# A change to a kernel

A Trainium2 kernel in Tile for eight cores. Each change is traced through the code before it is run; then its result is given, and at the end why.

## The reference

~~~python
import numpy as np
import jax
import jax.numpy as jnp
def _softmax(x, axis=-1):
    return jax.nn.softmax(x, axis=axis)
def _gelu(x):
    return jax.nn.gelu(x, approximate=True)
def _silu(x):
    return jax.nn.silu(x)
def _sigmoid(x):
    return jax.nn.sigmoid(x)
def _layernorm(x, axis=-1, eps=1e-05):
    m = jnp.mean(x, axis=axis, keepdims=True)
    v = jnp.var(x, axis=axis, keepdims=True)
    return (x - m) / jnp.sqrt(v + eps)
def _scatter_add(tgt, idx, src, axis=0):
    return tgt.at[idx].add(src)
def _segment_sum(src, seg, n):
    return jax.ops.segment_sum(src, seg, n)
kernel_name = 'mk_macaron_d1_jaxref_r8_d07b52'
def setup_float32(seed: int=0):
    np.random.seed(seed)
    _w = jnp.asarray
    def _L0_attn_setup():
        import jax, jax.numpy as jnp
        import numpy as np
        import math
        DIM = 128
        NUM_HEADS = 16
        BATCH = 2
        SEQ = 256
        def _get_attention_slopes(n):
            def pow2_slopes(n):
                start = 2 ** (-2 ** (-(math.log2(n) - 3)))
                return [start * start ** i for i in range(n)]
            if math.log2(n).is_integer():
                return pow2_slopes(n)
            c = 2 ** math.floor(math.log2(n))
            return pow2_slopes(c) + _get_attention_slopes(2 * c)[0::2][:n - c]
        key = jax.random.key(0)
        k1, k2, k3 = jax.random.split(key, 3)
        x = jax.random.normal(k1, (BATCH, SEQ, DIM), dtype=jnp.float32)
        w_qkv = jax.random.normal(k2, (DIM, 3 * DIM), dtype=jnp.float32) / np.sqrt(DIM)
        w_proj = jax.random.normal(k3, (DIM, DIM), dtype=jnp.float32) / np.sqrt(DIM)
        return {'x': x, 'w_qkv': w_qkv, 'w_proj': w_proj}
    _L0_attn_in = _L0_attn_setup()
    def _L0_ffn_setup():
        import jax, jax.numpy as jnp
        import numpy as np
        D_MODEL = 128
        HIDDEN = 256
        E_ROUTED = 14
        E_SHARED = 2
        TOP_K = 2
        EPS = 1e-09
        RMS_EPS = 1.1920929e-07
        def _ffn(xn, rw, W1, W2):
            ms = jnp.mean(xn * xn, axis=-1, keepdims=True)
            h = xn * jax.lax.rsqrt(ms + RMS_EPS) * rw
            return jax.nn.silu(h @ W1) @ W2
        key = jax.random.key(0)
        ks = jax.random.split(key, 9)
        B, T = (2, 128)
        x = jax.random.normal(ks[0], (B, T, D_MODEL), dtype=jnp.float32)
        router_w = jax.random.normal(ks[1], (D_MODEL, E_ROUTED), dtype=jnp.float32) * 0.006
        rms_w = jnp.ones((E_ROUTED, D_MODEL), dtype=jnp.float32)
        w1 = jax.random.normal(ks[2], (E_ROUTED, D_MODEL, HIDDEN), dtype=jnp.float32) * 0.02
        w2 = jax.random.normal(ks[3], (E_ROUTED, HIDDEN, D_MODEL), dtype=jnp.float32) * 0.02
        rms_w_s = jnp.ones((E_SHARED, D_MODEL), dtype=jnp.float32)
        w1_s = jax.random.normal(ks[4], (E_SHARED, D_MODEL, HIDDEN), dtype=jnp.float32) * 0.02
        w2_s = jax.random.normal(ks[5], (E_SHARED, HIDDEN, D_MODEL), dtype=jnp.float32) * 0.02
        return {'x': x, 'router_w': router_w, 'rms_w': rms_w, 'w1': w1, 'w2': w2, 'rms_w_s': rms_w_s, 'w1_s': w1_s, 'w2_s': w2_s}
    _L0_ffn_in = _L0_ffn_setup()
    _d = {'L0_attn_x': _L0_attn_in['x'], 'L0_attn_w_qkv': _L0_attn_in['w_qkv'], 'L0_attn_w_proj': _L0_attn_in['w_proj'], 'L0_ffn_router_w': _L0_ffn_in['router_w'], 'L0_ffn_rms_w': _L0_ffn_in['rms_w'], 'L0_ffn_w1': _L0_ffn_in['w1'], 'L0_ffn_w2': _L0_ffn_in['w2'], 'L0_ffn_rms_w_s': _L0_ffn_in['rms_w_s'], 'L0_ffn_w1_s': _L0_ffn_in['w1_s'], 'L0_ffn_w2_s': _L0_ffn_in['w2_s']}
    _x0 = _d['L0_attn_x']
    _d['L0_attn_x'] = jax.random.normal(jax.random.fold_in(jax.random.key(0), 1), (4, 1024, 128), dtype=_x0.dtype)
    del _x0
    return _d
def reference_float32(L0_attn_x, L0_attn_w_qkv, L0_attn_w_proj, L0_ffn_router_w, L0_ffn_rms_w, L0_ffn_w1, L0_ffn_w2, L0_ffn_rms_w_s, L0_ffn_w1_s, L0_ffn_w2_s):
    def _L0_attn_ref(x, w_qkv, w_proj):
        import jax, jax.numpy as jnp
        import numpy as np
        import math
        DIM = 128
        NUM_HEADS = 16
        BATCH = 2
        SEQ = 256
        def _get_attention_slopes(n):
            def pow2_slopes(n):
                start = 2 ** (-2 ** (-(math.log2(n) - 3)))
                return [start * start ** i for i in range(n)]
            if math.log2(n).is_integer():
                return pow2_slopes(n)
            c = 2 ** math.floor(math.log2(n))
            return pow2_slopes(c) + _get_attention_slopes(2 * c)[0::2][:n - c]
        B, N, D = x.shape
        H = NUM_HEADS
        Dh = D // H
        qkv = x @ w_qkv
        q, k, v = jnp.split(qkv, 3, axis=-1)
        split_heads = lambda t: t.reshape(B, N, H, Dh).transpose(0, 2, 1, 3)
        q, k, v = (split_heads(q), split_heads(k), split_heads(v))
        scale = Dh ** (-0.5)
        att = jnp.einsum('bhnd,bhmd->bhnm', q, k) * scale
        slopes = jnp.asarray(_get_attention_slopes(H), dtype=att.dtype)
        pos_bias = slopes[None, :, None, None] * jnp.arange(N, dtype=att.dtype)[None, None, None, :]
        att = att + pos_bias
        big_neg = jnp.finfo(att.dtype).min
        causal = jnp.tril(jnp.ones((N, N), dtype=bool))[None, None]
        att = jnp.where(causal, att, big_neg)
        att = jax.nn.softmax(att, axis=-1)
        out = jnp.einsum('bhnm,bhmd->bhnd', att, v)
        out = out.transpose(0, 2, 1, 3).reshape(B, N, D)
        return out @ w_proj
    def _L0_ffn_ref(x, router_w, rms_w, w1, w2, rms_w_s, w1_s, w2_s):
        import jax, jax.numpy as jnp
        import numpy as np
        D_MODEL = 128
        HIDDEN = 256
        E_ROUTED = 14
        E_SHARED = 2
        TOP_K = 2
        EPS = 1e-09
        RMS_EPS = 1.1920929e-07
        def _ffn(xn, rw, W1, W2):
            ms = jnp.mean(xn * xn, axis=-1, keepdims=True)
            h = xn * jax.lax.rsqrt(ms + RMS_EPS) * rw
            return jax.nn.silu(h @ W1) @ W2
        B, T, D = x.shape
        N = B * T
        xf = x.reshape(N, D)
        gates = jax.nn.softmax(xf @ router_w, axis=-1)
        top_v, top_i = jax.lax.top_k(gates, TOP_K)
        masked = jnp.zeros_like(gates).at[jnp.arange(N)[:, None], top_i].set(top_v)
        masked = masked / (masked.sum(axis=-1, keepdims=True) + EPS)
        routed = jax.vmap(lambda rw_, W1_, W2_: _ffn(xf, rw_, W1_, W2_))(rms_w, w1, w2)
        routed_out = jnp.einsum('end,ne->nd', routed, masked)
        shared = jax.vmap(lambda rw_, W1_, W2_: _ffn(xf, rw_, W1_, W2_))(rms_w_s, w1_s, w2_s).sum(0)
        return (routed_out + shared).reshape(B, T, D)
    x = L0_attn_x
    x = x + 0.5 * _L0_ffn_ref(_layernorm(x, axis=-1), L0_ffn_router_w, L0_ffn_rms_w, L0_ffn_w1, L0_ffn_w2, L0_ffn_rms_w_s, L0_ffn_w1_s, L0_ffn_w2_s)
    x = x + _L0_attn_ref(_layernorm(x, axis=-1), L0_attn_w_qkv, L0_attn_w_proj)
    x = x + 0.5 * _L0_ffn_ref(_layernorm(x, axis=-1), L0_ffn_router_w, L0_ffn_rms_w, L0_ffn_w1, L0_ffn_w2, L0_ffn_rms_w_s, L0_ffn_w1_s, L0_ffn_w2_s)
    return x
_drawn_inputs = setup_float32
def setup_float32(seed=0):
    import zlib
    import numpy as np
    out = dict(_drawn_inputs(seed))
    spreads = {'L0_ffn_rms_w': (1.0, 0.6), 'L0_ffn_rms_w_s': (1.0, 0.6)}
    factors = {}
    for name, (base, spread) in spreads.items():
        noise = np.random.default_rng([zlib.crc32(name.encode()), seed]).standard_normal(out[name].shape)
        drawn = base * np.exp(spread * noise) if base else spread * noise
        out[name] = jnp.asarray(drawn.astype(out[name].dtype))
    for name, factor in factors.items():
        out[name] = (out[name] * factor).astype(out[name].dtype)
    return out
def setup_inputs():
    return {k: jnp.asarray(v).astype(jnp.bfloat16) for k, v in setup_float32(0).items()}
def reference(**inputs):
    out = reference_float32(**{k: v.astype(jnp.float32) for k, v in inputs.items()})
    return jax.tree.map(lambda v: v.astype(jnp.bfloat16), out)
~~~

## The kernel

This version passes the check below. Lines that stand in the diff are not repeated here, as marked.

~~~python
import math
import ml_dtypes
import numpy as np
import concourse.bass as bass
from concourse import mybir
from concourse.libnrt import PhysicalAddress, get_dma_mask_from_physical, logical_to_physical_core_id
F32 = mybir.dt.float32
BF16 = mybir.dt.bfloat16
U32 = mybir.dt.uint32
ACT = mybir.ActivationFunctionType
ALU = mybir.AluOpType
AX = mybir.AxisListType
EPS = 1e-5
RMS_EPS = 1.1920929e-07
GATE_EPS = 1e-9
NODE = 128
CHIP = 8
H, DH = 16, 8
SCALE = DH ** -0.5
def input_shard_spec():
    return {"L0_attn_x": (("core_a", "core_b"), None, None)}
def _bf(a):
    return np.asarray(a, np.float32).astype(ml_dtypes.bfloat16)
def _split3(v):
    v = np.asarray(v, np.float64)
    hi = _bf(v).astype(np.float64)
    mid = _bf(v - hi).astype(np.float64)
    lo = _bf(v - hi - mid).astype(np.float64)
    return hi, mid, lo
def _tables():
    slopes = np.array([2.0 ** (-0.5 * (i + 1)) for i in range(H)]) / SCALE
    hi, mid, lo = _split3(slopes)
    kc = np.zeros((2, 128, 8, 2, 64), np.float32)
    qc = np.zeros((2, 128, 512), np.float32)
    mk = np.zeros((2, 128, 64), np.float32)
    sc = np.zeros((128, 8), np.float32)
    u = np.arange(512)
    for par in range(2):
        tok_own = 2 * u + par
        tok_peer = 2 * u + 1 - par
        for r in range(4):
            for s, tok in enumerate((tok_own, tok_peer)):
                t2 = tok.reshape(8, 64)
                for j in range(3):
                    kc[par, 32 * r + 8 + j, :, s, :] = 8 * (t2 // 8)
                    kc[par, 32 * r + 11 + j, :, s, :] = t2 % 8
            for j in range(2):
                qc[par, 32 * r + 14 + j] = 128 * (u // 64) + 64
        w = np.arange(64)
        ktok = np.concatenate([2 * w + par, 2 * w + 1 - par])
        qtok = 2 * w + par
        mk[par] = (ktok[:, None] <= qtok[None, :])
    for g in range(4):
        for r in range(4):
            h = 4 * g + r
            for j in range(2):
                sc[32 * r + 8 + 3 * j, g] = hi[h]
                sc[32 * r + 9 + 3 * j, g] = mid[h]
                sc[32 * r + 10 + 3 * j, g] = lo[h]
                sc[32 * r + 14 + j, 4 + g] = -(hi, mid)[j][h]
    return kc.reshape(2, 128, 1024), qc, mk, sc
def kernel(tc, ins, outs):
    nc = tc.nc
    x_in = ins["L0_attn_x"]
    out = outs[0]
    kc_np, qc_np, mk_np, sc_np = _tables()
    kc_d = nc.inline_tensor(_bf(kc_np), name="kc_tab")
    qc_d = nc.inline_tensor(_bf(qc_np), name="qc_tab")
    mk_d = nc.inline_tensor(_bf(mk_np), name="mk_tab")
    sc_d = nc.inline_tensor(sc_np, name="sc_tab")
    idf_d = nc.inline_tensor(np.eye(128, dtype=np.float32), name="idf_tab")
    idb_d = nc.inline_tensor(_bf(np.eye(128)), name="idb_tab")
    misc_np = np.zeros((128, 24), np.float32)
# ... lines 74 to 80 stand in the diff
        tc.sbuf_pool(name="big", bufs=1) as bp,
        tc.sbuf_pool(name="work", bufs=2) as wp,
# ... lines 83 to 91 stand in the diff
        nc.sync.dma_start(xt[:], xv[bass.ds(par, 1)].squeeze(0))
        rms_b = cp.tile([16, 128], BF16, name="rms_b")
        nc.scalar.dma_start(rms_b[0:2, :], ins["L0_ffn_rms_w_s"][:])
        nc.scalar.dma_start(rms_b[2:16, :], ins["L0_ffn_rms_w"][:])
        idb = cp.tile([128, 128], BF16, name="idb")
        nc.scalar.dma_start(idb[:], idb_d[:])
        w1 = bp.tile([128, 16, 256], BF16, name="w1")
        w2 = bp.tile([128, 16, 2, 128], BF16, name="w2")
        nc.scalar.dma_start(w1[:, 0:2], ins["L0_ffn_w1_s"][:].rearrange("e d f -> d e f"))
        misc = cp.tile([128, 24], F32, name="misc")
        nc.scalar.dma_start(misc[:], misc_d[:])
        idf = cp.tile([128, 128], F32, name="idf")
        nc.scalar.dma_start(idf[:], idf_d[:])
        nc.sync.dma_start(w1[:, 2:6], ins["L0_ffn_w1"][0:4].rearrange("e d f -> d e f"))
        rw_b = cp.tile([128, 14], BF16, name="rw_b")
        nc.scalar.dma_start(rw_b[:], ins["L0_ffn_router_w"][:])
        nc.scalar.dma_start(w2[:, 0:2], ins["L0_ffn_w2_s"][:].rearrange("e (p c) d -> p e c d", c=2))
        for a, b in ((4, 10), (10, 14)):
            nc.sync.dma_start(w1[:, 2 + a:2 + b], ins["L0_ffn_w1"][a:b].rearrange("e d f -> d e f"))
        for a, b in ((0, 4), (4, 10), (10, 14)):
            nc.sync.dma_start(w2[:, 2 + a:2 + b], ins["L0_ffn_w2"][a:b].rearrange("e (p c) d -> p e c d", c=2))
        wqkv = bp.tile([128, 3, 4, 4, 8], BF16, name="wqkv")
        nc.sync.dma_start(wqkv[:], ins["L0_attn_w_qkv"][:].rearrange("d (t g r k) -> d t g r k", t=3, g=4, r=4))
        wpj = bp.tile([128, 128], BF16, name="wpj")
        nc.sync.dma_start(wpj[:], ins["L0_attn_w_proj"][:])
        kc = bp.tile([128, 2, 512], BF16, name="kc")
        nc.sync.dma_start(kc[:], kc_d[:].rearrange("two p (s n) -> two p s n", s=2)[bass.ds(par, 1)].squeeze(0))
        qc = bp.tile([128, 512], BF16, name="qc")
        nc.sync.dma_start(qc[:], qc_d[:][bass.ds(par, 1)].squeeze(0))
        mk = cp.tile([128, 64], BF16, name="mk")
        nc.sync.dma_start(mk[:], mk_d[:][bass.ds(par, 1)].squeeze(0))
        sc = cp.tile([128, 8], F32, name="sc")
        nc.sync.dma_start(sc[:], sc_d[:])
        warm = cp.tile([128, 512], BF16, name="warm")
        nc.vector.memset(warm[:], 0.0)
# ... lines 127 to 135 stand in the diff
        wqa = bp.tile([128, 2, 4, 4, 32], BF16, name="wqa")
        vaug = bp.tile([128, 8, 16, 32], BF16, name="vaug")
        hown = bp.tile([128, 2, 256], BF16, name="hown")
        hpeer = bp.tile([128, 2, 256], BF16, name="hpeer")
        kaug = [bp.tile([128, 2, 512], BF16, name="kaug%d" % g) for g in range(4)]
        qaug = [bp.tile([128, 512], BF16, name="qaug%d" % g) for g in range(4)]
# ... lines 142 to 256 stand in the diff
                for e in range(2):
# ... lines 258 to 294 stand in the diff
        def engines(src, dst, n, skip=0):
            free = get_dma_mask_from_physical(src, dst)
            got = [e for e in range(16) if free >> e & 1][skip:skip + n]
            assert len(got) == n, (src, dst, free)
            return sum(1 << e for e in got)
        def send_peer(cc, s):
            for arm in tc.SwitchCoreId([mybir.EngineType.Pool], n=NODE):
                me = arm.pa.phys
                base = arm.logical - arm.logical % CHIP
                peer = phys(base + ((arm.logical % CHIP) ^ 1))
                pa = PhysicalAddress.from_phys(peer)
                cc.remote_dma(
                    hpeer[:, s], hown[:, s], remote_sem=cc.sems[s], pid=pa.pnc, routing_id=pa.rid,
                    dma_engine_mask=engines(me, peer, 8),
                )
            cc.wait_inc(cc.sems[s], 8, acquire=[hpeer[:, s]])
        def send_root(cc, s, fin):
            for arm in tc.SwitchCoreId([mybir.EngineType.Pool], n=NODE):
                me = arm.pa.phys
                rank = arm.logical % CHIP
                root = phys(arm.logical - rank)
                pa = PhysicalAddress.from_phys(root)
                for t in range(2):
                    cc.remote_dma(
                        obuf[:, 2 * s + t, rank // 2, rank % 2], fin[:, t], remote_sem=cc.sems[2 + s], pid=pa.pnc, routing_id=pa.rid,
                        dma_engine_mask=engines(me, root, 4, 4 * t),
                    )
                if rank == 0:
                    cc.wait_inc(cc.sems[2 + s], 64, acquire=[obuf[:, 2 * s:2 * s + 2]])
        def ho(s):
            return hown[:, s].rearrange("p (a n) -> p a n", a=4)
        def hp(s):
            return hpeer[:, s].rearrange("p (a n) -> p a n", a=4)
        def do_q(s, g):
            qp = pm.tile([128, 256], F32, name="qp", tag="m")
            nc.tensor.matmul(qp[:], wqa[:, 0, g].rearrange("d r k -> d (r k)"), hown[:, s], start=True, stop=True)
            nc.vector.scalar_tensor_tensor(qaug[g][:, 256 * s:256 * s + 256], qp[:], sc[:, g:g + 1], qc[:, 256 * s:256 * s + 256], ALU.add, ALU.add)
        def do_k(s, g):
            kp = pm.tile([128, 4, 2, 64], F32, name="kp", tag="m")
            wk = wqa[:, 1, g].rearrange("d r k -> d (r k)")
            nc.tensor.matmul(kp[:, :, 0], wk, ho(s), start=True, stop=True)
            nc.tensor.matmul(kp[:, :, 1], wk, hp(s), start=True, stop=True)
            nc.vector.scalar_tensor_tensor(kaug[g][:, s], kp[:].rearrange("p a b n -> p (a b n)"), sc[:, 4 + g:5 + g], kc[:, s], ALU.add, ALU.add)
        def do_v(s):
            wv = wqkv[:, 2].rearrange("d g r k -> d (g r k)")
            vp = pm.tile([128, 4, 16, 8], F32, name="vp", tag="m")
            for i, hx in enumerate((ho(s), hp(s))):
                for b in range(4):
                    nc.tensor.matmul(vp[64 * i:64 * i + 64, b].rearrange("p h k -> p (h k)"), hx[:, b], wv, start=True, stop=True, tile_position=(0, 64 * i))
            nc.vector.tensor_copy(vaug[:, 4 * s:4 * s + 4, :, 0:8].rearrange("p b h k -> p (b h) k"), vp[:].rearrange("p b h k -> p (b h) k"))
        def g_qk(s, gs, first_v=False):
            for n, g in enumerate(gs):
                if not (s and g < 0):
                    do_k(s, g)
                yield
                if first_v and n == 0:
                    do_v(s)
                    yield
        def g_q(s, gs):
            for g in gs:
                do_q(s, g)
                yield
        def s_units(s, gs):
            b = 4 * s
            units = []
            for g in gs:
                for rp in range(2):
                    if s:
                        units.append((rp, 512, [(g, 0, 0, 256, 0), (g, 1, 0, 256, 256)], False))
                        units.append((rp, 512, [(g, 2, 0, 256, 0), (g, 3, 0, 256, 256)], False))
                    units.append((rp, 512, [
                        (g, b, 0, 256, 192), (g, b + 3, 192, 64, 0), (g, b + 2, 128, 64, 64), (g, b + 1, 64, 64, 128),
                        (g, b + 2, 192, 64, 448)], True))
            for rp in range(2):
                units.append((rp, 256, [(gs[0], b + 1, 128, 128, 0), (gs[1], b + 1, 128, 128, 128)], False))
            return units
        def attention(hooks):
            units = []
            for s in range(2):
                for gs in ((0, 1), (2, 3)):
                    us = s_units(s, gs)
                    for n, u in enumerate(us):
                        units.append((s, gs, n, len(us), u))
            accs = {}
            done = {}
            seen = set()
# ... lines 381 to 389 stand in the diff
                        nc.tensor.matmul(
                            accs[(s, g)][32 * r:32 * r + 32, q0:q0 + w], vaug[:, kb, 4 * g + r], P[:, i, o:o + w],
                            start=(s, g, r) not in seen, stop=(n >= tot - 2),
                            tile_position=(0, 32 * r), skip_group_check=True,
                        )
                        seen.add((s, g, r))
# ... lines 396 to 405 stand in the diff
                    for j in range(2):
                        r = 2 * rp + j
                        ks = kaug[g][32 * r:32 * r + 16, kb // 4, 128 * (kb % 4):128 * (kb % 4) + 128]
                        nc.tensor.matmul(
                            S[:, j, o:o + w], ks, qaug[g][32 * r:32 * r + 16, 256 * s + q0:256 * s + q0 + w],
                            start=True, stop=True, tile_position=(32 * r, 0),
                        )
                P = pp_.tile([128, 2, 512], BF16, name="P")
                nc.scalar.activation(P[:, :, 0:wid], S[:, :, 0:wid], ACT.Exp, scale=SCALE)
                if masked:
# ... lines 416 to 444 stand in the diff
            pp = pm.tile([128, 2, 128], F32, name="pp", tag="m")
            for t in range(2):
                nc.tensor.matmul(pp[:, t], oT[:, t], wpj[:], start=True, stop=True)
            nc.vector.tensor_tensor(x2[:, 2 * s:2 * s + 2], pp[:], x1[:, 2 * s:2 * s + 2], ALU.add)
            yield
        def chain(*gens):
            for g in gens:
                yield from g
        nc.gpsimd.memset(obuf[:], 0.0)
        ov = out[:].rearrange("b (t p q) d -> p t b (q d)", t=4, q=2)
        ENG = {mybir.EngineType.Activation, mybir.EngineType.PE, mybir.EngineType.DVE}
# ... lines 456 to 586 stand in the diff
                    else:
                        lag = min(n - 6, 5)
                    while len(held) > lag:
                        flush(held.pop(0))
                    if n < 8:
                        next(f, None)
                while held:
                    flush(held.pop(0))
            for s in range(2):
                send_root(cc, s, fin[s])
                for t in range(2 * s, 2 * s + 2):
                    nc.sync.dma_start(ov[:, t], obuf[:, t].rearrange("p b q d -> p b (q d)"))
~~~

## The check

Each version is built for the chip and then run in the instruction-level simulator with its race detector on. The run must end, and the outputs must be finite and agree with the reference within bounds. A version can fail by a data race, a semaphore race, a deadlock, NaN or inf, wrong values, a read of memory that it has not written, or a refusal by the build. The simulator fills memory that was never written with NaN and refuses most reads of bytes that still belong to an earlier tile. Tile gives a tile its slot at its first write; tiles of one tag take their slots in the order in which the code first writes them, while other ready work may be reordered; a deadlock over slots is found when the kernel is built. The race detector takes semaphore waits and drains, with what follows from them, as order. Queue order serves between TensorE's matmuls and transposes, except in the row-tile case below; on another engine it does not order a compute instruction's write after an earlier compute instruction's read, whatever the distance. It also counts as data races, when nothing orders them, two engines on one PSUM bank and 32-partition quadrant, reads included; two matmuls from different row tiles of one tiling mode into one bank and quadrant; and two Pool instructions in which different Q7 cores both read or both write the same 16 partitions, the cores being counted from each operand's start partition. A wait on an engine's compute instruction covers its earlier compute instructions. Most reads of SBUF or PSUM bytes last written under another tensor's name are refused, padding included.

## Change 1, to the kernel above

~~~diff
--- before.py
+++ after.py
@@ -74,7 +74,7 @@
     misc_np[:, 0:14] = np.arange(14)[None, :]
     misc_np[:, 16:20] = -0.5
     misc_d = nc.inline_tensor(misc_np, name="misc_tab")
-    gd = [nc.dram_tensor("gates_dram%d" % s, [14, 256], BF16) for s in range(4)]
+    gd = [nc.dram_tensor("gates_dram%d" % s, [14, n], BF16) for s, n in enumerate((512, 256, 256))]
     par = nc.sync.partition_id() % 2
     with (
         tc.sbuf_pool(name="const", bufs=1) as cp,
@@ -83,9 +83,9 @@
         tc.sbuf_pool(name="abuf", bufs=14) as ap_,
         tc.sbuf_pool(name="gbuf", bufs=4) as gp_,
         tc.sbuf_pool(name="pbuf", bufs=6) as pp_,
-        tc.psum_pool(name="pz", bufs=2) as pz,
-        tc.psum_pool(name="pacc", bufs=2) as pacc,
-        tc.psum_pool(name="pm", bufs=2) as pm,
+        tc.psum_pool(name="pz", bufs=3) as pz,
+        tc.psum_pool(name="pacc", bufs=1) as pacc,
+        tc.psum_pool(name="pm", bufs=1) as pm,
     ):
         xt = bp.tile([128, 4, 128], BF16, name="xt")
         xv = x_in[0].rearrange("(t p two) d -> two p t d", two=2, p=128)
@@ -127,9 +127,10 @@
         tl = cp.tile([128, 8], F32, name="tl")
         nc.vector.memset(tl[:], 0.0)
         nc.scalar.activation(tl[:], tl[:], ACT.Silu)
-        for _ in range(14):
-            wz = pz.tile([128, 512], F32, name="wz", tag="z")
-            nc.tensor.matmul(wz[:], warm[:, 0:128], warm[:], start=True, stop=True)
+        def warmup(n):
+            for _ in range(n):
+                wz = pz.tile([128, 512], F32, name="wz", tag="z")
+                nc.tensor.matmul(wz[:], warm[:, 0:128], warm[:], start=True, stop=True)
         rw32 = cp.tile([128, 14], F32, name="rw32")
         rmsT = cp.tile([128, 16], F32, name="rmsT")
         w1s = bp.tile([128, 16, 256], BF16, name="w1s")
@@ -142,115 +143,116 @@
         x1 = bp.tile([128, 4, 128], F32, name="x1")
         x2 = bp.tile([128, 4, 128], F32, name="x2")
         obuf = bp.tile([128, 4, 4, 2, 128], BF16, name="obuf")
-        neg = misc[:, 16:18]
         def prep_w1(e, eng):
             eng.tensor_scalar(w1s[:, e], w1[:, e], rmsT[:, e:e + 1], None, ALU.mult)
-        def ln_stats(src, s):
-            mv = wp.tile([128, 2, 2], F32, name="mv")
-            st = wp.tile([128, 2, 6], F32, name="st")
-            for t in range(2):
-                nc.vector.bn_stats(st[:, t], src[:, 2 * s + t])
-            for t in range(2):
+        def ln_stats(src, n):
+            mv = wp.tile([128, n, 2], F32, name="mv%d" % n)
+            st = wp.tile([128, n, 6], F32, name="st%d" % n)
+            for t in range(n):
+                nc.vector.bn_stats(st[:, t], src[:, t])
+            for t in range(n):
                 nc.vector.bn_aggr(mv[:, t], st[:, t])
             return mv
         class Pre:
             pass
-        def g_norm(p, src, s):
-            mv = ln_stats(src, s)
-            ab = wp.tile([128, 2, 2], F32, name="ab")
+        def g_norm(p, src, n, h32_eng):
+            mv = ln_stats(src, n)
+            ab = wp.tile([128, 2, n], F32, name="ab%d" % n)
             nc.vector.tensor_scalar(ab[:, 1], mv[:, :, 1], 1.0 + RMS_EPS, RMS_EPS * EPS, ALU.mult, ALU.add)
-            pw = wp.tile([128, 2, 2], F32, name="pw")
-            nc.gpsimd.tensor_tensor(pw[:, 1], ab[:, 1], neg, ALU.pow)
+            pw = wp.tile([128, 2, n], F32, name="pw%d" % n)
+            nc.gpsimd.tensor_tensor(pw[:, 1], ab[:, 1], misc[:, 16:16 + n], ALU.pow)
             nc.vector.tensor_scalar(ab[:, 0], mv[:, :, 1], EPS, None, ALU.add)
-            nc.gpsimd.tensor_tensor(pw[:, 0], ab[:, 0], neg, ALU.pow)
-            yield
-            xs = wp.tile([128, 2, 128], F32, name="xs")
-            tp = pm.tile([128, 2, 128], F32, name="tp", tag="m")
-            for t in range(2):
-                nc.vector.tensor_scalar(xs[:, t], src[:, 2 * s + t], mv[:, t, 0:1], pw[:, 1, t:t + 1], ALU.subtract, ALU.mult)
+            nc.gpsimd.tensor_tensor(pw[:, 0], ab[:, 0], misc[:, 16:16 + n], ALU.pow)
+            yield
+            xs = wp.tile([128, n, 128], F32, name="xs%d" % n)
+            tp = pm.tile([128, n, 128], F32, name="tp%d" % n, tag="m")
+            for t in range(n):
+                nc.vector.tensor_scalar(xs[:, t], src[:, t], mv[:, t, 0:1], pw[:, 1, t:t + 1], ALU.subtract, ALU.mult)
                 nc.tensor.transpose(tp[:, t], xs[:, t], idf[:])
-            yield
-            p.h16 = wp.tile([128, 256], BF16, name="h16")
-            nc.vector.tensor_copy(p.h16[:], tp[:])
-            yield
-            p.h32 = wp.tile([128, 256], F32, name="h32")
-            nc.vector.tensor_copy(p.h32[:], tp[:])
-            p.ir = wp.tile([128, 2], F32, name="ir")
+            h16 = wp.tile([128, 128 * n], BF16, name="h16_%d" % n)
+            p.h16 = [h16[:, 256 * i:256 * i + 256] for i in range(n // 2)]
+            tpf = tp[:].rearrange("p t n -> p (t n)")
+            for i in range(n // 2):
+                nc.vector.tensor_copy(p.h16[i], tpf[:, 256 * i:256 * i + 256])
+            p.h32 = wp.tile([128, 128 * n], F32, name="h32_%d" % n)
+            if h32_eng is nc.scalar:
+                nc.scalar.activation(p.h32[:], tpf, ACT.Copy)
+            else:
+                nc.vector.tensor_copy(p.h32[:], tpf)
+            p.ir = wp.tile([128, n], F32, name="ir%d" % n)
             nc.vector.tensor_tensor(p.ir[:], pw[:, 0], ab[:, 1], ALU.mult)
             nc.vector.tensor_tensor(p.ir[:], p.ir[:], pw[:, 1], ALU.mult)
-        def g_gates(p, dram):
-            lp = pm.tile([128, 2, 14], F32, name="lp", tag="m")
-            for t in range(2):
+        def g_gates(p, n, dram):
+            W = lambda shape, dt, name: wp.tile(shape, dt, name="%s_%d" % (name, n))
+            lp = pm.tile([128, n, 14], F32, name="lp%d" % n, tag="m")
+            for t in range(n):
                 nc.tensor.matmul(lp[:, t], p.h32[:, 128 * t:128 * t + 128], rw32[:], start=True, stop=True)
-            lg = wp.tile([128, 2, 14], F32, name="lg")
-            nc.vector.tensor_tensor(lg[:], lp[:], p.ir[:].unsqueeze(2).to_broadcast([128, 2, 14]), ALU.mult)
-            m8 = wp.tile([128, 2, 8], F32, name="m8")
-            i8 = wp.tile([128, 2, 8], U32, name="i8")
-            for t in range(2):
+            lg = W([128, n, 14], F32, "lg")
+            nc.vector.tensor_tensor(lg[:], lp[:], p.ir[:].unsqueeze(2).to_broadcast([128, n, 14]), ALU.mult)
+            m8 = W([128, n, 8], F32, "m8")
+            i8 = W([128, n, 8], U32, "i8")
+            for t in range(n):
                 nc.vector.max(m8[:, t], lg[:, t])
-            ee = wp.tile([128, 2, 2, 14], F32, name="ee")
-            d = wp.tile([128, 2, 14], F32, name="d")
-            nc.vector.tensor_tensor(d[:], lg[:], m8[:, :, 0:1].to_broadcast([128, 2, 14]), ALU.subtract)
-            for t in range(2):
+            ee = W([128, n, 2, 14], F32, "ee")
+            d = W([128, n, 14], F32, "d")
+            nc.vector.tensor_tensor(d[:], lg[:], m8[:, :, 0:1].to_broadcast([128, n, 14]), ALU.subtract)
+            for t in range(n):
                 nc.vector.max_index(i8[:, t], m8[:, t], lg[:, t])
-            idx = wp.tile([128, 2, 2], F32, name="idx")
+            yield
+            th = W([128, n, 14], F32, "th")
+            nc.scalar.activation(th[:], d[:], ACT.Tanh, scale=0.5)
+            idx = W([128, n, 2], F32, "idx")
             nc.vector.tensor_copy(idx[:], i8[:, :, 0:2])
-            io = misc[:, 0:14].unsqueeze(1).to_broadcast([128, 2, 14])
-            o1 = wp.tile([128, 2, 14], F32, name="o1")
-            o2 = wp.tile([128, 2, 14], F32, name="o2")
-            nc.vector.tensor_tensor(o1[:], io, idx[:, :, 0:1].to_broadcast([128, 2, 14]), ALU.is_equal)
-            nc.vector.tensor_tensor(o2[:], io, idx[:, :, 1:2].to_broadcast([128, 2, 14]), ALU.is_equal)
+            io = misc[:, 0:14].unsqueeze(1).to_broadcast([128, n, 14])
+            o1 = W([128, n, 14], F32, "o1")
+            o2 = W([128, n, 14], F32, "o2")
+            nc.vector.tensor_tensor(o1[:], io, idx[:, :, 0:1].to_broadcast([128, n, 14]), ALU.is_equal)
+            nc.vector.tensor_tensor(o2[:], io, idx[:, :, 1:2].to_broadcast([128, n, 14]), ALU.is_equal)
+            yield
+            nc.vector.tensor_scalar(th[:], th[:], -1.0, 1.0, ALU.mult, ALU.add)
             nc.vector.tensor_tensor(o1[:], o1[:], o2[:], ALU.add)
-            yield
-            th = wp.tile([128, 2, 14], F32, name="th")
-            nc.scalar.activation(th[:], d[:], ACT.Tanh, scale=0.5)
-            yield
-            nc.vector.tensor_scalar(th[:], th[:], -1.0, 1.0, ALU.mult, ALU.add)
-            rc = wp.tile([128, 2, 14], F32, name="rc")
+            rc = W([128, n, 14], F32, "rc")
             nc.vector.reciprocal(rc[:], th[:])
-            nc.vector.tensor_scalar(ee[:, 0], rc[:], 2.0, -1.0, ALU.mult, ALU.add)
-            nc.vector.tensor_tensor(ee[:, 1], ee[:, 0], o1[:], ALU.mult)
-            sm = wp.tile([128, 2, 2], F32, name="sm")
+            nc.vector.tensor_scalar(ee[:, :, 0], rc[:], 2.0, -1.0, ALU.mult, ALU.add)
+            nc.vector.tensor_tensor(ee[:, :, 1], ee[:, :, 0], o1[:], ALU.mult)
+            sm = W([128, n, 2], F32, "sm")
             nc.vector.tensor_reduce(sm[:], ee[:], AX.X, ALU.add)
-            dn = wp.tile([128, 2], F32, name="dn")
-            nc.vector.scalar_tensor_tensor(dn[:], sm[:, 0], GATE_EPS, sm[:, 1], ALU.mult, ALU.add)
+            dn = W([128, n], F32, "dn")
+            nc.vector.scalar_tensor_tensor(dn[:], sm[:, :, 0], GATE_EPS, sm[:, :, 1], ALU.mult, ALU.add)
             nc.vector.reciprocal(dn[:], dn[:])
-            if dram is None:
-                nc.vector.tensor_scalar(dn[:], dn[:], 0.5, None, ALU.mult)
-            p.gt = wp.tile([128, 2, 14], F32, name="gt")
-            nc.vector.tensor_tensor(p.gt[:], ee[:, 1], dn[:].unsqueeze(2).to_broadcast([128, 2, 14]), ALU.mult)
-            if dram is None:
-                return
-            gp = pm.tile([14, 2, 128], F32, name="gp", tag="m")
-            for t in range(2):
-                nc.tensor.transpose(gp[:, t], p.gt[:, t], idf[:])
-            yield
-            gT = wp.tile([14, 256], BF16, name="gT")
+            gt = W([128, n, 14], F32, "gt")
+            nc.vector.tensor_tensor(gt[:], ee[:, :, 1], dn[:].unsqueeze(2).to_broadcast([128, n, 14]), ALU.mult)
+            gp = pm.tile([14, n, 128], F32, name="gp%d" % n, tag="m")
+            for t in range(n):
+                nc.tensor.transpose(gp[:, t], gt[:, t], idf[:])
+            gT = W([14, 128 * n], BF16, "gT")
             nc.vector.tensor_copy(gT[:], gp[:])
             nc.sync.dma_start(dram[:], gT[:])
-            p.G = wp.tile([128, 14, 256], BF16, name="G")
-            nc.sync.dma_start(p.G[:, 0:6], dram[0:6].partition_broadcast(128))
-            nc.sync.dma_start(p.G[:, 6:14], dram[6:14].partition_broadcast(128))
+            G = W([128, n // 2, 14, 256], BF16, "G")
+            for i in range(n // 2):
+                nc.sync.dma_start(G[:, i, 0:6], dram[0:6, 256 * i:256 * i + 256].partition_broadcast(128))
+                nc.sync.dma_start(G[:, i, 6:14], dram[6:14, 256 * i:256 * i + 256].partition_broadcast(128))
+            p.G = [G[:, i] for i in range(n // 2)]
         def run(*gens):
             for g in gens:
                 for _ in g:
                     pass
         def new_y():
-            return pacc.tile([128, 2, 128], F32, name="y", tag="acc")
-        def u_z(k, p):
+            return pacc.tile([128, 2, 2, 128], F32, name="y", tag="acc")
+        def u_z(k, h16):
             z = pz.tile([128, 2, 2, 256], F32, name="z", tag="z")
             for e in range(2):
                 for c in range(2):
-                    nc.tensor.matmul(z[:, e, c], w1s[:, 2 * k + e, c::2], p.h16[:], start=True, stop=True)
+                    nc.tensor.matmul(z[:, e, c], w1s[:, 2 * k + e, c::2], h16, start=True, stop=True)
             a = ap_.tile([128, 2, 2, 256], BF16, name="a")
             nc.scalar.activation(a[:], z[:], ACT.Silu)
             return a
-        def u_gate(k, p, a):
+        def u_gate(k, G, a, eng):
             if k == 0:
                 return a
             a2 = gp_.tile([128, 2, 2, 256], BF16, name="a2")
-            gv = p.G[:, 2 * k - 2:2 * k].unsqueeze(2).to_broadcast([128, 2, 2, 256])
-            nc.vector.tensor_tensor(a2[:], a[:], gv, ALU.mult)
+            gv = G[:, 2 * k - 2:2 * k].unsqueeze(2).to_broadcast([128, 2, 2, 256])
+            eng.tensor_tensor(a2[:], a[:], gv, ALU.mult)
             return a2
         def u_y(k, a, y):
             for t in range(2):
@@ -258,37 +260,21 @@
                     for c in range(2):
                         nc.tensor.matmul(
                             y[:, t], a[:, e, c, 128 * t:128 * t + 128], w2[:, 2 * k + e, c],
-                            start=(k == 0 and t == 0 and e == 0 and c == 0), stop=(k == 7 and e == 1 and c == 1),
+                            start=(k == 0 and e == 0 and c == 0), stop=(k == 7 and e == 1 and c == 1),
                             skip_group_check=True,
                         )
-        def u_post(k, a, p, dst):
-            ye = pacc.tile([128, 2, 2, 128], F32, name="ye", tag="acc")
-            for t in range(2):
-                for e in range(2):
-                    for c in range(2):
-                        nc.tensor.matmul(
-                            ye[:, t, e], a[:, e, c, 128 * t:128 * t + 128], w2[:, 2 * k + e, c],
-                            start=(t == 0 and e == 0 and c == 0), stop=(c == 1), skip_group_check=True,
-                        )
-            return ye
-        def u_acc(k, ye, p, dst):
-            for t in range(2):
-                for e in range(2):
-                    g = 2 * k - 2 + e
-                    nc.vector.scalar_tensor_tensor(dst[:, t], ye[:, t, e], p.gt[:, t, g:g + 1], dst[:, t], ALU.mult, ALU.add)
         def g_attn_h(s):
-            mv = ln_stats(x1, s)
+            mv = ln_stats(x1[:, 2 * s:2 * s + 2], 2)
             va = wp.tile([128, 2], F32, name="va")
             nc.vector.tensor_scalar(va[:], mv[:, :, 1], EPS, None, ALU.add)
             rs = wp.tile([128, 2], F32, name="rs")
-            nc.gpsimd.tensor_tensor(rs[:], va[:], neg, ALU.pow)
+            nc.gpsimd.tensor_tensor(rs[:], va[:], misc[:, 16:18], ALU.pow)
             yield
             hn = wp.tile([128, 2, 128], BF16, name="hn")
             tp = pm.tile([128, 256], BF16, name="tpb", tag="m")
             for t in range(2):
                 nc.vector.tensor_scalar(hn[:, t], x1[:, 2 * s + t], mv[:, t, 0:1], rs[:, t:t + 1], ALU.subtract, ALU.mult)
                 nc.tensor.transpose(tp[:, 128 * t:128 * t + 128], hn[:, t], idb[:])
-            yield
             nc.vector.tensor_copy(hown[:, s], tp[:])
         def phys(logical):
             return logical_to_physical_core_id(logical, 0, trn_type="TRN2")
@@ -381,9 +367,10 @@
             pend = []
             def pv(item):
                 s, gs, n, tot, (rp, wid, pieces, masked), P = item
-                for g in gs:
-                    if (s, g) not in accs:
-                        accs[(s, g)] = pacc.tile([128, 256], F32, name="acc", tag="acc")
+                if (s, gs[0]) not in accs:
+                    pair = pacc.tile([128, 2, 256], F32, name="acc", tag="acc")
+                    for n2, g in enumerate(gs):
+                        accs[(s, g)] = pair[:, n2]
                 for g, kb, q0, w, o in pieces:
                     for i in range(2):
                         r = 2 * rp + i
@@ -396,10 +383,9 @@
                 if n == tot - 1:
                     for g in gs:
                         ab = wp.tile([128, 256], BF16, name="accs%d" % g)
-                        nc.vector.tensor_copy(ab[:], accs[(s, g)][:])
+                        nc.vector.tensor_copy(ab[:], accs[(s, g)])
                         done[(s, g)] = ab
             for i, (s, gs, n, tot, u) in enumerate(units):
-                hooks(i, done)
                 rp, wid, pieces, masked = u
                 S = pz.tile([128, 2, 512], F32, name="S", tag="z")
                 for g, kb, q0, w, o in pieces:
@@ -416,29 +402,26 @@
                     v = P[:, :, 0:256].rearrange("p i (a n) -> p i a n", a=4)
                     nc.vector.tensor_tensor(v, v, mk[:].unsqueeze(1).unsqueeze(1).to_broadcast([128, 2, 4, 64]), ALU.mult)
                 pend.append((s, gs, n, tot, u, P))
-                if len(pend) > 2:
+                hooks(i, done)
+                if len(pend) > 3:
                     pv(pend.pop(0))
             while pend:
                 pv(pend.pop(0))
             return done
         def g_out(s, done):
-            tps = []
+            tp = pm.tile([128, 2, 16, 32], BF16, name="otp", tag="m")
             for t in range(2):
-                tp = pm.tile([128, 16, 32], BF16, name="otp", tag="m")
                 for g in range(4):
-                    nc.tensor.transpose(tp[:, 4 * g:4 * g + 4].rearrange("p r k -> p (r k)"), done[(s, g)][:, 128 * t:128 * t + 128], idb[:])
-                tps.append(tp)
-            os_ = []
-            for t in range(2):
-                rec = wp.tile([128, 16, 1], F32, name="rec")
-                nc.vector.reciprocal(rec[:], tps[t][:, :, 8:9])
-                o_ = wp.tile([128, 16, 8], BF16, name="o_")
-                nc.vector.tensor_tensor(o_[:], tps[t][:, :, 0:8], rec[:].to_broadcast([128, 16, 8]), ALU.mult)
-                os_.append(o_)
+                    nc.tensor.transpose(tp[:, t, 4 * g:4 * g + 4].rearrange("p r k -> p (r k)"), done[(s, g)][:, 128 * t:128 * t + 128], idb[:])
+            rec = wp.tile([128, 2, 16, 1], F32, name="rec")
+            nc.vector.reciprocal(rec[:], tp[:, :, :, 8:9])
+            o_ = wp.tile([128, 2, 16, 8], BF16, name="o_")
+            nc.vector.tensor_tensor(o_[:], tp[:, :, :, 0:8], rec[:].to_broadcast([128, 2, 16, 8]), ALU.mult)
+            os_ = [o_[:, 0], o_[:, 1]]
             yield
             tq = pm.tile([128, 2, 128], BF16, name="tq", tag="m")
             for t in range(2):
-                nc.tensor.transpose(tq[:, t], os_[t][:].rearrange("p h k -> p (h k)"), idb[:])
+                nc.tensor.transpose(tq[:, t], os_[t].rearrange("p h k -> p (h k)"), idb[:])
             oT = wp.tile([128, 2, 128], BF16, name="oT")
             nc.vector.tensor_copy(oT[:], tq[:])
             yield
@@ -456,131 +439,106 @@
         with tc.collective(
             replica_groups=[list(range(8))], shared_outs=[hpeer[:], obuf[:]], sems=4,
         ) as cc:
-            PA, PB = Pre(), Pre()
+            p = Pre()
             with tc.manual_schedule(engines=ENG):
+                warmup(8)
                 rmp = pm.tile([128, 16], BF16, name="rmp", tag="m")
                 nc.tensor.transpose(rmp[:], rms_b[:], idb[0:16, 0:16])
+                warmup(5)
                 nc.vector.tensor_copy(rmsT[:], rmp[:])
-                nA, nB = g_norm(PA, xt, 0), g_norm(PB, xt, 1)
-                next(nA)
-                prep_w1(0, nc.vector)
-                prep_w1(1, nc.vector)
-                next(nB)
-                next(nA)
-                next(nA)
+                for e in range(4):
+                    nc.scalar.activation(w1s[:, e], w1[:, e], ACT.Copy, scale=rmsT[:, e:e + 1])
+                nn = g_norm(p, xt, 4, nc.scalar)
+                next(nn)
+                run(nn)
                 a = {}
-                a[0] = u_z(0, PA)
-                run(nA)
-                prep_w1(2, nc.vector)
-                prep_w1(3, nc.vector)
+                seq = [(s, k) for s in range(2) for k in range(8)]
+                def z_next():
+                    s, k = seq[len(a)]
+                    a[(s, k)] = u_z(k, p.h16[s])
+                z_next()
                 nc.vector.tensor_copy(rw32[:], rw_b[:])
-                a[1] = u_z(1, PA)
-                gA = g_gates(PA, None)
-                next(gA)
-                next(nB)
-                prep_w1(4, nc.vector)
-                prep_w1(5, nc.vector)
-                a[2] = u_z(2, PA)
-                next(gA)
-                next(nB)
-                run(nB)
-                prep_w1(6, nc.vector)
-                prep_w1(7, nc.vector)
+                gg = g_gates(p, 4, gd[0])
+                next(gg)
+                z_next()
+                for e in range(4, 8):
+                    prep_w1(e, nc.vector)
                 for e in range(8, 16):
                     prep_w1(e, nc.gpsimd)
-                y = new_y()
-                u_y(0, a[0], y)
-                a[3] = u_z(3, PA)
-                run(gA)
-                nc.vector.scalar_tensor_tensor(x1[:, 0:2], y[:], 0.5, xt[:, 0:2], ALU.mult, ALU.add)
-                ye = {1: u_post(1, a[1], PA, None)}
-                u_acc(1, ye[1], PA, x1[:, 0:2])
-                a[4] = u_z(4, PA)
-                gB = g_gates(PB, gd[1])
-                next(gB)
-                ye[2] = u_post(2, a[2], PA, None)
-                u_acc(2, ye[2], PA, x1[:, 0:2])
-                a[5] = u_z(5, PA)
-                next(gB)
-                ye[3] = u_post(3, a[3], PA, None)
-                a[6] = u_z(6, PA)
-                next(gB)
-                u_acc(3, ye[3], PA, x1[:, 0:2])
-                run(gB)
-                ye[4] = u_post(4, a[4], PA, None)
-                u_acc(4, ye[4], PA, x1[:, 0:2])
-                a[7] = u_z(7, PA)
-                b = {}
-                for k in (5, 6, 7):
-                    ye[k] = u_post(k, a[k], PA, None)
-                    u_acc(k, ye[k], PA, x1[:, 0:2])
-                    b[k - 5] = u_z(k - 5, PB)
+                next(gg)
+                z_next()
+                run(gg)
+                y = [None, None]
+                def y_one(s, k):
+                    if k == 0:
+                        y[s] = yy[:, s]
+                    eng = nc.vector
+                    u_y(k, u_gate(k, None if k == 0 else p.G[s], a[(s, k)], eng), y[s])
+                yy = new_y()
+                z_next()
+                y_one(0, 0)
+                while len(a) < 10:
+                    z_next()
+                y_one(1, 0)
+                for k in range(1, 8):
+                    y_one(0, k)
+                    if len(a) < 16:
+                        z_next()
                 nc.gpsimd.memset(wqa[:], 0.0)
                 for t in range(2):
                     nc.gpsimd.tensor_copy(wqa[:, t, :, :, 0:8], wqkv[:, t])
                 hA = g_attn_h(0)
+                nc.vector.scalar_tensor_tensor(x1[:, 0:2], y[0], 0.5, xt[:, 0:2], ALU.mult, ALU.add)
+                y_one(1, 1)
                 next(hA)
-                y = new_y()
-                u_y(0, b[0], y)
-                b[3] = u_z(3, PB)
-                next(hA)
+                y_one(1, 2)
                 run(hA)
-                b[4] = u_z(4, PB)
+                y_one(1, 3)
             send_peer(cc, 0)
             with tc.manual_schedule(engines=ENG):
                 nc.gpsimd.memset(vaug[:], 1.0)
-                for k in range(1, 4):
-                    u_y(k, u_gate(k, PB, b[k]), y)
-                    if k + 4 < 8:
-                        b[k + 4] = u_z(k + 4, PB)
-                    do_q(0, k - 1)
-                do_q(0, 3)
+                for k in range(4, 8):
+                    y_one(1, k)
+                    do_q(0, k - 4)
+                nc.vector.scalar_tensor_tensor(x1[:, 2:4], y[1], 0.5, xt[:, 2:4], ALU.mult, ALU.add)
+                hB = g_attn_h(1)
+                next(hB)
                 do_k(0, 0)
-                u_y(4, u_gate(4, PB, b[4]), y)
+                run(hB)
                 do_v(0)
-                u_y(5, u_gate(5, PB, b[5]), y)
                 do_k(0, 1)
-                for k in range(6, 8):
-                    u_y(k, u_gate(k, PB, b[k]), y)
-                nc.vector.scalar_tensor_tensor(x1[:, 2:4], y[:], 0.5, xt[:, 2:4], ALU.mult, ALU.add)
-                run(g_attn_h(1))
             send_peer(cc, 1)
             with tc.manual_schedule(engines=ENG):
                 p0, p1 = Pre(), Pre()
-                todo = {}
                 state = {}
                 def hooks(i, done):
-                    if i == 1:
-                        do_k(0, 2)
-                    elif i == 2:
-                        do_k(0, 3)
-                    elif 5 <= i < 9:
-                        do_q(1, i - 5)
-                    elif i == 9:
+                    if i < 2:
+                        do_k(0, 2 + i)
+                    elif 3 <= i < 7:
+                        do_q(1, i - 3)
+                    elif i == 8:
                         do_v(1)
-                    elif 10 <= i < 14:
-                        do_k(1, i - 10)
-                    elif i == 15:
-                        state["f"] = chain(g_out(0, done), g_norm(p0, x2, 0), iter([None]), g_gates(p0, gd[2]))
+                    elif 9 <= i < 13:
+                        do_k(1, i - 9)
+                    elif i == 16:
+                        state["f"] = chain(g_out(0, done), g_norm(p0, x2[:, 0:2], 2, nc.vector), iter([None]), g_gates(p0, 2, gd[1]))
                     if "f" in state:
                         next(state["f"], None)
                 done = attention(hooks)
                 run(state["f"])
-                f = chain(g_out(1, done), g_norm(p1, x2, 1), g_gates(p1, gd[3]))
+                f = chain(g_out(1, done), g_norm(p1, x2[:, 2:4], 2, nc.vector), g_gates(p1, 2, gd[2]))
                 fin = [wp.tile([128, 2, 128], BF16, name="fin") for _ in range(2)]
-                seq = [(0, k) for k in range(8)] + [(1, k) for k in range(8)]
-                ys = [None, None]
+                y2 = new_y()
                 P2 = (p0, p1)
                 held = []
                 def flush(item):
-                    s, k, a = item
-                    if ys[s] is None:
-                        ys[s] = new_y()
-                    u_y(k, u_gate(k, P2[s], a), ys[s])
+                    s, k, a_ = item
+                    G = None if k == 0 else P2[s].G[0]
+                    u_y(k, u_gate(k, G, a_, nc.vector), y2[:, s])
                     if k == 7:
-                        nc.vector.scalar_tensor_tensor(fin[s][:], ys[s][:], 0.5, x2[:, 2 * s:2 * s + 2], ALU.mult, ALU.add)
+                        nc.vector.scalar_tensor_tensor(fin[s][:], y2[:, s], 0.5, x2[:, 2 * s:2 * s + 2], ALU.mult, ALU.add)
                 for n, (s, k) in enumerate(seq):
-                    held.append((s, k, u_z(k, P2[s])))
+                    held.append((s, k, u_z(k, P2[s].h16[0])))
                     next(f, None)
                     if n < 8:
                         lag = 2
~~~

### Trace

1. Hunks in order.
- `gd`: three DRAM tensors, widths 512, 256, 256.
- PSUM pools: `pz` 2→3, `pacc` 2→1, `pm` 2→1.
- `warmup(n)`: the same matmuls on tag "z", now called with 8 and 5.
- `ln_stats`, `g_norm`, `g_gates`: take a width n (4 or 2), and gates now always go through DRAM and `G`.
- `new_y`: [128,2,2,128], two halves s in one tile. `u_z`, `u_gate` take slices.
- `u_y`: `start` loses its `t == 0` term. `u_post`, `u_acc` are removed.
- `g_attn_h`: slices, one yield fewer.
- `pv`: one `pair` tile [128,2,256] holds both heads groups of `gs`.
- hooks move after the Exp, and `pend` goes to 3.
- `g_out`: one `otp` for both t. The main schedule is rewritten.

2. PSUM space. `z` and `S` are 2·2·256·4 = 4096 B, two banks; three slots make 6. `y` is 2·2·128·4 = 2048 B and `pair` is 2·256·4 = 2048 B, so `pacc` has 1 bank. In `pm`, `tp4` is 4·128·4 = 2048 B, `gp4` 2048 B, `otp` 2·16·32·2 = 2048 B: 1 bank. 6+1+1 = 8, which exactly fits.

3. SBUF growth. `G_4` is 2·14·256·2 = 14336 B, twice 28672; `G_2` is 14336 in two slots, as the old `G` was. Printed tiles come to roughly 192 KiB against about 208 usable, which leaves room.

4. Slot deadlock in `pm`, one slot? Each tile is written and read out before its generator yields: `lp` into `lg`, `gp` into `gT`, `otp` into `o_`, `tq` into `oT`, `pp` into `x2`. `do_k`, `do_q`, `do_v` read theirs at once. The hooks' last `do_k` is i=12 and `state["f"]` starts at i=16. No cycle.

5. Slot deadlock in `pacc`, one slot? `yy` ends with the read into `x1[:, 2:4]`, written before attention starts. A `pair` ends with the copies into `accs%d` at `n == tot - 1`, before the next pair's first write. `y2` is first written in `flush`, after attention. Pool "abuf": ten `a` tiles are live at `while len(a) < 10`, below 14. `pend` holds at most 4 `P`, of 6. None blocks.

6. First reads. `w1s[:, 0:4]` is written by ScalarE before the first `z_next`; e 4..7 by VectorE and 8..15 by Pool before the third. `rw32` precedes `g_gates`. `misc[:, 16:20]` holds -0.5. `p.G` is set by `run(gg)` before any k≥1 gate. All written.

7. VectorE reads `y[0]` into `x1[:, 0:2]` while TensorE continues with `y_one(1, 1)` in the same bank. These are one tensor, and Tile orders two engines on the same bank, so no PSUM race follows.

8. Accumulation in `u_y`: what does `start=(k == 0 and e == 0 and c == 0)` clear? The Trainium skill's PSUM page states that a first matmul clears the written bits of the whole 2 KiB bank on the quadrants it writes, not merely its own columns, and that a later matmul without the flag overwrites where the bit is clear. Trip `u_y(0, …, y[0])`: t=0 starts and adds three; t=1 starts and clears t=0's bits. `y_one(1, 0)` follows, starting twice more, so both t of `y[0]` have clear bits, and `y[1]` t=0 too. At `y_one(0, 1)` the first matmul on t=0 overwrites the k=0 sum. Experts 0 and 1 (the shared ones) vanish from `y[0]` and from half of `y[1]`. Wrong, finite. The later `y2` repeats this at least for t=0 of each half.

9. The same question for `pair`. `start=(s, g, r) not in seen` is unchanged, but g and its partner now share a bank; the output is partitions 32r..32r+31, exactly quadrant r. For gs=(0,1), s=0: all wide units of g=0 come first, setting columns 0..255 in every quadrant. Then g=1's first piece in quadrant r has start and clears that quadrant's bits over the whole bank, g=0's columns included. Next come the two closing units, `(gs[0], b + 1, 128, 128, 0)`. Their g=0 matmul has no start, finds clear bits, and overwrites columns 128..255. After it these hold only key block b+1; the diagonal blocks b+2 and b+3 are lost.

10. Are the results finite? Take head 0 (g=0, r=0), s=0, kb=1, query columns 192..255, that is chunk u//64 = 3. `qc` gives reference 128·3+64 = 448. The keys of block 1 are tokens 128..255. The slope is 2^-0.5 = 0.707 after SCALE. The largest exponent is 0.707·(255−448) ≈ −136, plus a q·k term of a few units. e^-136 is about 1e-59, below fp32's subnormals, so `ACT.Exp` gives 0 in every `P` element there. In the correct order the diagonal block saves the denominator; here it has been overwritten.

11. Following the zeros: `vaug` columns 8.. are 1.0, so the denominator row 8 is a sum of zero `P`, 0. `accs0` copies 0, `otp` transposes it, `nc.vector.reciprocal(rec[:], tp[:, :, :, 8:9])` yields inf, and `tp[:, :, :, 0:8]` times `rec` is 0·inf = NaN. It passes through `oT`, the `wpj` matmul, `x2`, and the final sum into `fin`. The transpose is itself a matmul against `idb`, but its inputs there are finite zeros, so the NaN starts at `rec`.

12. Is that on every schedule? TensorE keeps program order, and the order g=0 wide units, g=1 start, closing units is fixed by `s_units` and `pend`. For gs=(2,3) head 8's slope is 2^-4.5, so only wrong values arise there.

13. Hook order after the Exp: `kaug[2]`, `kaug[3]` are made at i=0, 1. For s=0 a pair has 2·2+2 = 6 units, so group 2 is first read at i=6. `qaug` for s=1 comes at i=3..6, `do_v(1)` at 8, `do_k(1, g)` at 9..12, all before s=1 starts at i=12 except `do_k(1, 3)`, made at i=12 for group 3, read later. `done[(0, 3)]` is set once unit 11 is popped, at i=14, before 16. Closed.

14. Weighing: no build, slot or ordering fault appears. Two lost-accumulation faults are certain. The `u_y` one comes first in time but is finite and moves values modestly; the `pair` one leaves a zero denominator for head 0, so inf and NaN are expected to reach the output and be the reported failure. Plain wrong values are the second possibility.

Verdict before the run: it produces NaN or inf (chance of passing: 3 in 100).

### Result

The version produced NaN or inf.

~~~text
concourse.bass_interp.WorkerFailure: Worker process crashed during simulation: 1 (exit code 1), 5 (exit code 1), 6 (exit code 1), 7 (exit code 1), 8 (exit code 1)
Worker 1 raised bass_rust.NonfiniteError: rec_1274 has 1024 nonfinite elements, 3.125%
(The other workers' errors are in this exception's `raised`, and on stderr.)
~~~

## Trying a fix

Steps 9 to 11 hold: `rec`, broadcast over 8 columns, reads as 32768 elements. The 1024 nonfinite ones are 128 zero denominators, 64 queries each in heads 0 and 1. One start per bank and quadrant is needed, and likewise in `u_y`, step 8.

~~~diff
--- before.py
+++ after.py
@@ -255,5 +255,5 @@
             eng.tensor_tensor(a2[:], a[:], gv, ALU.mult)
             return a2
-        def u_y(k, a, y):
+        def u_y(k, a, y, first):
             for t in range(2):
                 for e in range(2):
@@ -261,5 +261,5 @@
                         nc.tensor.matmul(
                             y[:, t], a[:, e, c, 128 * t:128 * t + 128], w2[:, 2 * k + e, c],
-                            start=(k == 0 and e == 0 and c == 0), stop=(k == 7 and e == 1 and c == 1),
+                            start=(first and k == 0 and t == 0 and e == 0 and c == 0), stop=(k == 7 and e == 1 and c == 1),
                             skip_group_check=True,
                         )
@@ -377,8 +377,8 @@
                         nc.tensor.matmul(
                             accs[(s, g)][32 * r:32 * r + 32, q0:q0 + w], vaug[:, kb, 4 * g + r], P[:, i, o:o + w],
-                            start=(s, g, r) not in seen, stop=(n >= tot - 2),
+                            start=(s, gs[0], r) not in seen, stop=(n >= tot - 2),
                             tile_position=(0, 32 * r), skip_group_check=True,
                         )
-                        seen.add((s, g, r))
+                        seen.add((s, gs[0], r))
                 if n == tot - 1:
                     for g in gs:
@@ -474,5 +474,5 @@
                         y[s] = yy[:, s]
                     eng = nc.vector
-                    u_y(k, u_gate(k, None if k == 0 else p.G[s], a[(s, k)], eng), y[s])
+                    u_y(k, u_gate(k, None if k == 0 else p.G[s], a[(s, k)], eng), y[s], s == 0)
                 yy = new_y()
                 z_next()
@@ -535,5 +535,5 @@
                     s, k, a_ = item
                     G = None if k == 0 else P2[s].G[0]
-                    u_y(k, u_gate(k, G, a_, nc.vector), y2[:, s])
+                    u_y(k, u_gate(k, G, a_, nc.vector), y2[:, s], s == 0)
                     if k == 7:
                         nc.vector.scalar_tensor_tensor(fin[s][:], y2[:, s], 0.5, x2[:, 2 * s:2 * s + 2], ALU.mult, ALU.add)
~~~

Each `pair` now starts once per quadrant, and `yy` and `y2` start once, in the half with s = 0, which the code writes first. The other columns find clear bits, overwrite once and then accumulate. No tile, slot or engine order changes, so space and deadlock risk stay as built. What remains is a fault in the tail that the NaN hid, such as a wrong value or a race after `g_out(0, done)`; the printed lines show none. Chance of passing: 88 in 100.

The patched version passed the check.

The pass confirms that the patch cures the fault in the simulator; the patched version was not run on a chip. It adds no order and gives up nothing of the change: the packed banks and the single slots stay. The `pair` and `u_y` hunks ran only together, and the message came from `rec`, so no run proves the `u_y` hunks alone.

## Why change 1 failed

The deciding rule is the one on the Trainium skill's page on PSUM: a start clears the written bits of the whole bank on its quadrants, and a later matmul without it overwrites where they are clear.

Before the change each group's `acc` tile had its own bank, and `u_y` started only at `t == 0`.

A chip would be harmed too: the page reports this loss as measured on trn2, without any error.

The trace in hindsight. The forecast before the run was right. Steps 9 and 10 and the zero denominator of step 11 decided it by the real cause.

Step 5 is false: "ten `a` tiles are live". Ten are allocated, but `y_one(0, 0)` precedes the `while`, so nine are still unread.

Step 11 is false: "the NaN starts at `rec`". By its own arithmetic `rec` holds inf; NaN would first arise in `o_`. So the fix section's "Steps 9 to 11 hold" goes too far for that clause. Step 14 expected the inf and NaN "to reach the output"; the run stopped at `rec`.

Steps 10 and 11 worked out head 0 only, and step 12 adds only heads of the second pair; head 1 is missing. Its slope of 0.5 gives an exponent of about 0.5·(255−448) ≈ −96, and e^-96 is about 2e-42, below what a bf16 `P` can hold. The message gives only a count; that it falls on heads 0 and 1 is inferred from the slopes, and 2 · 64 fits it.

The second fault, in step 8, is real by the same rule, and the patched version removes it too. That the changed version was built and ran as far as `rec` already settles space and slots.

To carry over. When accumulators that had a PSUM bank each are packed into one bank, check that no matmul with `start` is issued in a bank and quadrant while another group there still has matmuls to add. If the groups are open together, only the first matmul issued there may carry `start`. Groups that follow one another, each finished before the next starts, may each carry it.
